# Macaron block: half feed-forward, Mamba selective scan, half feed-forward

A Trainium2 kernel in Tile, and a series of changes to it. Each change is traced through the code, then its result is given.

The kernel runs 16 chunks of 256 tokens through a selective scan and weaves the two half feed-forward layers in as background `Work` items that `do` issues between scan units. For each of 8 channel tiles and 4 state groups, `unit` forms the decay with an exponential on ScalarE, the input term on GpSimd and the scan on VectorE, and `add_up` sums over states on TensorE into `yps`. `head` and `rest` compute the step sizes `dd` two channel tiles at a time, `rows` copies them to DRAM and `spread` reads them back replicated into `rep`. Instructions that would make an engine wait are put in the list `deferred`; nonzero-cost Works count its entries down and `settle` empties it first in, first out. Tile pools with 1 to 15 slots hold the data, pinned instructions keep program order, and dependencies through tiles are tracked automatically.

## The inputs

The reference program's inputs, by name, type and shape:

~~~text
L0_attn_x: float32 [4, 1024, 512]
L0_attn_W_in: float32 [2048, 512]
L0_attn_conv_w: float32 [1024, 4]
L0_attn_conv_b: float32 [1024]
L0_attn_Wx: float32 [160, 1024]
L0_attn_dt_ln_w: float32 [128]
L0_attn_b_ln_w: float32 [16]
L0_attn_c_ln_w: float32 [16]
L0_attn_Wdt: float32 [1024, 128]
L0_attn_dt_bias: float32 [1024]
L0_attn_A: float32 [1024, 16]
L0_attn_D: float32 [1024]
L0_attn_Wout: float32 [512, 1024]
L0_ffn_gate_w: float32 [1408, 512]
L0_ffn_up_w: float32 [1408, 512]
L0_ffn_down_w: float32 [512, 1408]
L0_ffn_gate_s: float32 [1408]
L0_ffn_up_s: float32 [1408]
L0_ffn_down_s: float32 [512]
~~~

## The kernel

This version passes the check below.

~~~python
from contextlib import ExitStack
import concourse.bass as bass
import concourse.tile as tile
from concourse import mybir
from concourse.masks import make_identity
from concourse._compat import with_exitstack
F32 = mybir.dt.float32
AF = mybir.ActivationFunctionType
ALU = mybir.AluOpType
PSUM = bass.MemoryType.PSUM
P = 128
B, L, H = 4, 1024, 512
I, N, K, R = 1024, 16, 4, 128
INTER = 1408
EPS = 1e-5
KH = H // P
NI = I // P
NF = INTER // P
T = 256
J = T // P
CPB = L // T
NCS = B * CPB
Q = 32
S = P // Q
NS = N // S
BC = 2 * N
RO = R + BC
HEAD = 10
LEAD = 13
BEGUN = 7
THREE = (1, 3, 5, 8, 10, 12)
RING = 15
@with_exitstack
def macaron_kernel(ctx: ExitStack, tc: tile.TileContext, a: dict, out: bass.AP):
    nc = tc.nc
    const = ctx.enter_context(tc.tile_pool(name="const", bufs=1))
    small = ctx.enter_context(tc.tile_pool(name="small", bufs=4))
    p1 = ctx.enter_context(tc.tile_pool(name="p1", bufs=1))
    p2 = ctx.enter_context(tc.tile_pool(name="p2", bufs=2))
    p3 = ctx.enter_context(tc.tile_pool(name="p3", bufs=3))
    p4 = ctx.enter_context(tc.tile_pool(name="p4", bufs=4))
    p8 = ctx.enter_context(tc.tile_pool(name="p8", bufs=8))
    ring = ctx.enter_context(tc.tile_pool(name="ring", bufs=RING))
    dram = ctx.enter_context(tc.tile_pool(name="scratch", bufs=1, space=bass.MemoryType.DRAM))
    dram4 = ctx.enter_context(tc.tile_pool(name="scratch4", bufs=4, space=bass.MemoryType.DRAM))
    ps_a = ctx.enter_context(tc.tile_pool(name="ps_a", bufs=4, space=PSUM))
    ps_y = ctx.enter_context(tc.tile_pool(name="ps_y", bufs=1, space=PSUM))
    ps_m = ctx.enter_context(tc.tile_pool(name="ps_m", bufs=3, space=PSUM))
    yps = ps_y.tile([P, 2, T], F32, name="yps")
    ident = const.tile([P, P], F32, name="ident")
    make_identity(nc, ident)
    neg_half = const.tile([P, 4], F32, name="neg_half")
    nc.gpsimd.memset(neg_half, -0.5)
    fold = const.tile([P, Q], F32, name="fold")
    nc.vector.tensor_tensor(fold, ident[:, 0:Q], ident[:, Q : 2 * Q], ALU.add)
    for s in range(2, S):
        nc.vector.tensor_tensor(fold, fold, ident[:, s * Q : (s + 1) * Q], ALU.add)
    gate_s = const.tile([P, NF], F32, name="gate_s")
    up_s = const.tile([P, NF], F32, name="up_s")
    conv_w = const.tile([P, NI, K], F32, name="conv_w")
    conv_b = const.tile([P, NI], F32, name="conv_b")
    dt_b = const.tile([P, NI], F32, name="dt_b")
    d_w = const.tile([P, NI], F32, name="d_w")
    a_w = const.tile([P, NI * S, NS], F32, name="a_w")
    ln_w = const.tile([P, RO], F32, name="ln_w")
    ds2 = const.tile([P, H], F32, name="ds2")
    w_x = const.tile([P, NI, RO], F32, name="w_x")
    w_dt = const.tile([P, I], F32, name="w_dt")
    state = const.tile([P, NI * S, NS], F32, name="state")
    g_all = const.tile([P, NI, T], F32, name="g")
    back = const.tile([P, KH, K - 1], F32, name="back")
    def load_small():
        nc.scalar.dma_start(out=gate_s, in_=a["gate_s"])
        nc.scalar.dma_start(out=up_s, in_=a["up_s"])
        for t, n in ((conv_w, "conv_w"), (conv_b, "conv_b"), (dt_b, "dt_bias"), (d_w, "D"), (a_w, "A")):
            nc.scalar.dma_start(out=t, in_=a[n])
        for o, n, m in ((0, "dt_ln_w", R), (R, "b_ln_w", N), (R + N, "c_ln_w", N)):
            nc.scalar.dma_start(out=ln_w[:, o : o + m], in_=a[n].partition_broadcast(P))
        nc.scalar.dma_start(out=ds2, in_=a["down_s"].partition_broadcast(P))
        nc.vector.tensor_scalar(ds2, ds2, 0.5, None, ALU.mult)
    def load(**kw):
        return tc.keep_in_program_order(nc.sync.dma_start(**kw))
    def load_resident():
        load(out=w_x, in_=a["Wx"].rearrange("(k p) o -> p k o", p=P))
        load(out=w_dt, in_=a["Wdt"])
    class Work:
        def __init__(self, cost, vector, emit, blocks=(), until=None, settled=False):
            self.cost, self.vector, self.emit, self.settled = cost, vector, emit, settled
            self.blocks, self.until = blocks, until or self
    queue = []
    given, held = {}, {}
    def fetch():
        while queue and sum(map(len, held.values())) < LEAD:
            w = queue[0]
            got = given.setdefault(id(w), [])
            name, it = w.blocks[len(got)]
            t = ring.tile([P, H], F32, tag="w", name=f"w_{name}")
            load(out=t, in_=a[name][it])
            got.append(t)
            held.setdefault(id(w.until), []).append(t)
            if len(got) == len(w.blocks):
                queue.pop(0)
    stores = []
    def store(out, in_):
        stores.append([0, out, in_])
    def write(age=0):
        while stores and stores[0][0] >= age:
            _, out, in_ = stores.pop(0)
            load(out=out, in_=in_)
    pin = tc.keep_in_program_order
    deferred = []
    def defer(parts, emit):
        deferred.append([parts, emit])
    def passed(entries):
        for e in entries:
            e[0] -= 1
        while deferred and deferred[0][0] <= 0:
            deferred.pop(0)[1]()
    def settle():
        while deferred:
            deferred.pop(0)[1]()
    def do(w):
        if w.settled:
            settle()
        before = list(deferred) if w.cost else []
        if w.blocks:
            got = given.pop(id(w))
            assert len(got) == len(w.blocks)
            w.emit(got)
        else:
            w.emit()
        passed(before)
        held.pop(id(w), None)
        fetch()
        for x in stores:
            x[0] += 1
        write(2)
    NOTHING = Work(0, 0, lambda: None)
    def then(f, *args):
        return Work(0, 0, lambda: f(*args))
    def cols(t):
        return t.rearrange("p (k o) -> p k o", k=KH)
    x1 = [dram.tile([P, H], F32, name=f"x1_{r}") for r in range(B * L // P)]
    x2 = [dram.tile([P, H], F32, name=f"x2_{r}") for r in range(B * L // P)]
    def stats(src, name):
        stt = small.tile([P, nc.vector.BN_STATS_DIM], F32, tag="st", name=f"st{name}")
        mv = small.tile([P, nc.vector.BN_AGGR_DIM], F32, tag="mv", name=f"mv{name}")
        ve = small.tile([P, 1], F32, tag="ve", name=f"ve{name}")
        rs = small.tile([P, 1], F32, tag="rs", name=f"rs{name}")
        nb = small.tile([P, 1], F32, tag="nb", name=f"nb{name}")
        nc.vector.bn_stats(stt, src)
        nc.vector.bn_aggr(mv, stt)
        nc.gpsimd.tensor_scalar(ve, mv[:, 1:2], EPS, None, ALU.add)
        nc.gpsimd.tensor_tensor(rs, ve, neg_half[:, 0:1], ALU.pow)
        nc.gpsimd.tensor_scalar(nb, mv[:, 0:1], rs, -1.0, ALU.mult, ALU.mult)
        xn = p3.tile([P, H], F32, tag="xn", name=f"xn{name}")
        cell = [xn, lambda: pin(nc.scalar.activation(xn, src, AF.Identity, bias=nb, scale=rs))]
        defer(1, lambda: cell[1] and (cell[1](), cell.__setitem__(1, None)))
        return cell
    def flip(cell, dst, name, more=lambda: None):
        xn, norm = cell
        if norm:
            norm()
            cell[1] = None
        tp = ps_m.tile([P, KH, P], F32, tag="mm", name=f"tp{name}")
        for k in range(KH):
            nc.tensor.transpose(tp[:, k, :], xn[:, k * P : (k + 1) * P], ident)
        def out_of():
            pin(nc.scalar.copy(dst, tp))
            more()
        defer(1, out_of)
    class FFN:
        def __init__(self, name, tiles):
            self.name, self.tiles = name, tiles
            self.n = len(tiles) * P
            self.x = {}
        def load(self):
            if any(stage == 2 for stage, _ in self.tiles):
                settle()
                write()
            for t, (stage, r) in enumerate(self.tiles):
                if t in self.x:
                    continue
                x = self.x[t] = p8.tile([P, H], F32, tag="xf", name=f"xf{self.name}_{t}")
                load(out=x, in_=a["x"][r * P : (r + 1) * P, :] if stage == 1 else x2[r])
        def stats(self, t):
            return stats(self.x[t], f"f{self.name}_{t}")
        def flip(self, xn, t):
            if not hasattr(self, "xT"):
                self.xT = p1.tile([P, KH, 2 * T], F32, tag="fxT", name=f"fxT{self.name}")
            flip(xn, self.xT[:, :, t * P : (t + 1) * P], f"f{self.name}_{t}")
        def product(self, name, it, t):
            o = ps_m.tile([P, 2 * T], F32, tag="mm", name=f"{name}{self.name}_{it}")
            w = cols(t)
            for k in range(KH):
                nc.tensor.matmul(
                    o[:, : self.n], lhsT=w[:, k, :], rhs=self.xT[:, k, : self.n],
                    start=(k == 0), stop=(k == KH - 1),
                )
            return o[:, : self.n]
        def gate(self):
            self.done = 0
            def part(it):
                def emit(w):
                    if it == 0:
                        self.hd = p1.tile([P, NF, 2 * T], F32, tag="hd", name=f"hd{self.name}")
                    gp = self.product("gate_w", it, w[0])
                    nc.scalar.activation(
                        self.hd[:, it, : self.n], gp, AF.Copy, scale=gate_s[:, it : it + 1]
                    )
                    if it % 4 == 3 or it == NF - 1:
                        h = self.hd[:, self.done : it + 1, : self.n]
                        nc.scalar.activation(h, h, AF.Silu)
                        self.done = it + 1
                return Work(KH * self.n, 0, emit, [("gate_w", it)], settled=it == 0)
            return [part(it) for it in range(NF)]
        def up(self):
            def part(it):
                def emit(w):
                    up = self.product("up_w", it, w[0])
                    h = self.hd[:, it, : self.n]
                    nc.vector.scalar_tensor_tensor(h, up, up_s[:, it : it + 1], h, ALU.mult, ALU.mult)
                return Work(KH * self.n, self.n, emit, [("up_w", it)])
            return [part(it) for it in range(NF)]
        def down(self):
            wd = []
            def part(t):
                def emit(w=None):
                    wd.extend(w or [])
                    nm = f"{self.name}_{t}"
                    op = ps_m.tile([P, H], F32, tag="mm", name=f"fo{nm}")
                    for it in range(NF):
                        nc.tensor.matmul(
                            op, lhsT=self.hd[:, it, t * P : (t + 1) * P], rhs=wd[it],
                            start=(it == 0), stop=(it == NF - 1),
                        )
                    x = self.x[t]
                    tmp = p2.tile([P, H], F32, tag="tmp", name=f"tmp{nm}")
                    stage, r = self.tiles[t]
                    def scaled():
                        pin(nc.vector.tensor_tensor(tmp, op, ds2, ALU.mult))
                        defer(1, added)
                    def added():
                        pin(nc.gpsimd.tensor_tensor(x, x, tmp, ALU.add))
                        store(x1[r] if stage == 1 else out[r * P : (r + 1) * P, :], x)
                    defer(1, scaled)
                return Work(NF * H, H, emit, [("down_w", it) for it in range(NF)] if t == 0 else ())
            r = [part(t) for t in range(len(self.tiles))]
            r[0].until, r[0].settled = r[-1], True
            return r
    st = {k: {} for k in range(NCS)}
    def prep_load(k):
        settle()
        write()
        for j in range(J):
            x = st[k]["xi", j] = p4.tile([P, H], F32, tag="xi", name=f"xi{k}_{j}")
            load(out=x, in_=x1[k * J + j])
    def prep_stats(k, j):
        return stats(st[k]["xi", j], f"m{k}_{j}")
    def prep_flip(k, j, xn):
        if j == 0:
            st[k]["xnT"] = p1.tile([P, KH, K - 1 + T], F32, tag="xnT", name=f"mxT{k}")
        xnT = st[k]["xnT"]
        def edges():
            if j == 0 and k % CPB == 0:
                pin(nc.gpsimd.memset(xnT[:, :, 0 : K - 1], 0.0))
            elif j == 0:
                pin(nc.gpsimd.tensor_copy(xnT[:, :, 0 : K - 1], back))
            if j == J - 1:
                pin(nc.gpsimd.tensor_copy(back, xnT[:, :, T : T + K - 1]))
        o = K - 1 + j * P
        flip(xn, xnT[:, :, o : o + P], f"m{k}_{j}", edges)
    def prep_conv(k):
        def part(i):
            def emit(w):
                if i == 0:
                    st[k]["u"] = p2.tile([P, NI, T], F32, tag="u", name=f"u{k}")
                u = st[k]["u"]
                hp = ps_m.tile([P, 512], F32, tag="mm", name=f"hp{k}_{i}")
                w = cols(w[0])
                for kk in range(KH):
                    nc.tensor.matmul(
                        hp[:, : K - 1 + T], lhsT=w[:, kk, :], rhs=st[k]["xnT"][:, kk, :],
                        start=(kk == 0), stop=(kk == KH - 1),
                    )
                nc.scalar.activation(
                    u[:, i, :], hp[:, 0:T], AF.Identity,
                    bias=conv_b[:, i : i + 1], scale=conv_w[:, i, 0:1],
                )
                def taps():
                    for q in range(1, K):
                        pin(nc.vector.scalar_tensor_tensor(
                            u[:, i, :], hp[:, q : q + T], conv_w[:, i, q : q + 1], u[:, i, :],
                            ALU.mult, ALU.add,
                        ))
                    if i == NI - 1:
                        defer(1, lambda: pin(nc.scalar.activation(u, u, AF.Silu)))
                defer(1, taps)
            return Work(KH * T, 4 * T, emit, [("W_in", i)], settled=i == 0)
        return [part(i) for i in range(NI)]
    def prep_params(k):
        d = st[k]
        sn = [None] * J
        parts = ((0, R), (R, N), (R + N, N))
        def product(j):
            def emit():
                if j == 0:
                    d["sp"] = ps_m.tile([P, J, T], F32, tag="mm", name=f"sp{k}")
                sp = d["sp"]
                for i in range(NI):
                    nc.tensor.matmul(
                        sp[:, j, :RO], lhsT=d["u"][:, i, j * P : (j + 1) * P], rhs=w_x[:, i, :],
                        start=(i == 0), stop=(i == NI - 1),
                    )
                if j == J - 1:
                    scaled(sp)
            return Work(NI * RO, H, emit, settled=j == 0)
        def scaled(sp):
            todo = []
            for j in range(J):
                nm = f"{k}_{j}"
                sq = p1.tile([P, RO], F32, tag="sq", name=f"sq{nm}")
                ss = small.tile([P, 3], F32, tag="ss", name=f"ss{nm}")
                rr = small.tile([P, 3], F32, tag="rr", name=f"rr{nm}")
                sn[j] = p2.tile([P, RO], F32, tag="sn", name=f"sn{nm}")
                for q, (o, m) in enumerate(parts):
                    nc.scalar.activation(
                        sq[:, o : o + m], sp[:, j, o : o + m], AF.Square, accum_out=ss[:, q : q + 1]
                    )
                nc.gpsimd.tensor_scalar(ss[:, 0:1], ss[:, 0:1], 1.0 / R, EPS, ALU.mult, ALU.add)
                nc.gpsimd.tensor_scalar(ss[:, 1:3], ss[:, 1:3], 1.0 / N, EPS, ALU.mult, ALU.add)
                nc.gpsimd.tensor_tensor(rr, ss, neg_half[:, 0:3], ALU.pow)
                todo.append((j, rr))
            def weigh():
                for j, rr in todo:
                    for q, (o, m) in enumerate(parts):
                        pin(nc.vector.scalar_tensor_tensor(
                            sn[j][:, o : o + m], sp[:, j, o : o + m], rr[:, q : q + 1],
                            ln_w[:, o : o + m], ALU.mult, ALU.mult,
                        ))
            defer(1, weigh)
        def turn():
            tsT = d["tsT"] = p1.tile([P, T], F32, tag="tsT", name=f"tsT{k}")
            bcT = p1.tile([BC, T], F32, tag="bcT", name=f"bcT{k}")
            t1 = ps_m.tile([P, 2, T], F32, tag="mm", name=f"t1{k}")
            for j in range(J):
                c = slice(j * P, (j + 1) * P)
                nc.tensor.transpose(t1[:, 0, c], sn[j][:, 0:R], ident)
                nc.tensor.transpose(t1[0:BC, 1, c], sn[j][:, R:RO], ident)
            nc.vector.tensor_copy(tsT, t1[:, 0, :])
            nc.vector.tensor_copy(bcT, t1[0:BC, 1, :])
            row = dram4.tile([BC // S, S, T], F32, tag="bcd", name=f"bcd{k}")
            load(out=row.rearrange("g s t -> (g s) t"), in_=bcT)
            bc = d["bc"] = p2.tile([P, BC // S, T], F32, tag="bc", name=f"bc{k}")
            for s in range(S):
                load(
                    out=bc[s * Q : (s + 1) * Q],
                    in_=row[:, s, :].unsqueeze(0).to_broadcast([Q, BC // S, T]),
                )
            d["ready"] = True
        return [product(j) for j in range(J)] + [NOTHING, Work(2 * J * P, H, turn, settled=True)]
    def head(k, i):
        d = st[k]
        nm = f"{k}_{i}"
        dp = ps_m.tile([P, 2, T], F32, tag="mm", name=f"dp{nm}")
        z = p1.tile([P, 2, T], F32, tag="z", name=f"z{nm}")
        e = p1.tile([P, 2, T], F32, tag="e", name=f"e{nm}")
        lg = p1.tile([P, 2, T], F32, tag="lg", name=f"lg{nm}")
        dd = p2.tile([P, 2, 2, T], F32, tag="dd", name=f"dd{nm}")
        de = dd[:, :, 0, :]
        for q in range(2):
            nc.tensor.matmul(
                dp[:, q, :], lhsT=w_dt[:, (i + q) * P : (i + q + 1) * P], rhs=d["tsT"],
                start=True, stop=True,
            )
        for q in range(2):
            nc.scalar.activation(z[:, q, :], dp[:, q, :], AF.Abs, bias=dt_b[:, i + q : i + q + 1])
            nc.scalar.activation(dd[:, q, 0, :], dp[:, q, :], AF.Relu, bias=dt_b[:, i + q : i + q + 1])
        nc.scalar.activation(z, z, AF.Exp, scale=-1.0)
        nc.scalar.activation(lg, z, AF.Ln, bias=1.0)
        def rest():
            pin(nc.gpsimd.tensor_scalar(e, z, 1.0, 1.0, ALU.add, ALU.subtract))
            pin(nc.gpsimd.tensor_tensor(e, e, z, ALU.subtract))
            pin(nc.gpsimd.tensor_tensor(lg, lg, e, ALU.subtract))
            pin(nc.gpsimd.tensor_tensor(de, de, lg, ALU.add))
            pin(nc.gpsimd.tensor_tensor(dd[:, :, 1, :], de, d["u"][:, i : i + 2, :], ALU.mult))
        d["rest", i] = rest
        d["dd", i] = dd[:, 0]
        d["dd", i + 1] = dd[:, 1]
    def rest(k, i):
        st[k]["rest", i]()
    def rows(k, i):
        row = st[k]["row", i] = dram4.tile([S, Q, 2 * T], F32, tag="row", name=f"row{k}_{i}")
        load(out=row.rearrange("j p t -> (j p) t"), in_=st[k]["dd", i].rearrange("p a t -> p (a t)"))
    def spread(k, i):
        rep = st[k]["rep", i] = p2.tile([P, S, 2, T], F32, tag="rep", name=f"rep{k}_{i}")
        for s in range(S):
            load(
                out=rep[s * Q : (s + 1) * Q].rearrange("p j a t -> p j (a t)"),
                in_=st[k]["row", i].rearrange("j p t -> p j t"),
            )
    def gate(k):
        def part(i):
            def emit(w):
                assert k == 0 or ("gated", i) in st[k - 1]
                gp = ps_m.tile([P, 512], F32, tag="mm", name=f"gp{k}_{i}")
                w = cols(w[0])
                for kk in range(KH):
                    nc.tensor.matmul(
                        gp[:, :T], lhsT=w[:, kk, :], rhs=st[k]["xnT"][:, kk, K - 1 :],
                        start=(kk == 0), stop=(kk == KH - 1),
                    )
                nc.scalar.copy(g_all[:, i, :], gp[:, :T])
                if i == NI - 1:
                    nc.scalar.activation(g_all, g_all, AF.Silu)
            return Work(KH * T, 0, emit, [("W_in", NI + i)])
        return [part(i) for i in range(NI)]
    def unit(k, i, g):
        d = st[k]
        rep = d["rep", i]
        first, last = k % CPB == 0, k % CPB == CPB - 1
        nm = f"{k}_{i}_{g}"
        b0 = i * S
        if g == 0:
            d["yp"] = yps[:, i % 2, :]
        yp = d["yp"]
        pr = p3.tile([P, S, T], F32, tag="pr", name=f"pr{nm}")
        for h in range(0, S, 2):
            hs = slice(h, h + 2)
            da = ps_a.tile([P, 2, T], F32, tag="da", name=f"da{nm}_{h}")
            sb = p4.tile([P, 2, T], F32, tag="sb", name=f"sb{nm}_{h}")
            for j in range(2):
                nc.scalar.activation(
                    da[:, j, :], rep[:, h + j, 0, :], AF.Exp, scale=a_w[:, b0 + h + j, g : g + 1]
                )
            nc.gpsimd.tensor_tensor(
                sb, rep[:, hs, 1, :], d["bc"][:, g : g + 1, :].to_broadcast([P, 2, T]), ALU.mult
            )
            for j in range(2):
                nc.vector.tensor_tensor_scan(
                    da[:, j, :], da[:, j, :], sb[:, j, :],
                    0.0 if first else state[:, b0 + h + j, g : g + 1], ALU.mult, ALU.add,
                )
            if not last:
                nc.scalar.copy(state[:, b0 + h : b0 + h + 2, g : g + 1], da[:, :, T - 1 : T])
            nc.vector.tensor_tensor(
                pr[:, hs, :], da, d["bc"][:, NS + g : NS + g + 1, :].to_broadcast([P, 2, T]), ALU.mult
            )
        summed.append((k, i, g, yp, pr))
    summed = []
    def add_up():
        k, i, g, yp, pr = summed.pop(0)
        for j in range(S):
            nc.tensor.matmul(
                yp[j * Q : (j + 1) * Q, :], lhsT=fold, rhs=pr[:, j, :],
                start=(g == 0), stop=(g == NS - 1),
            )
        if g == NS - 1:
            u = st[k]["u"][:, i, :]
            nc.vector.scalar_tensor_tensor(u, u, d_w[:, i : i + 1], yp, ALU.mult, ALU.add)
    def gated(k, i):
        u = st[k]["u"][:, i, :]
        nc.gpsimd.tensor_tensor(u, u, g_all[:, i, :], ALU.mult)
        st[k]["gated", i] = True
    def tail_load(k):
        for j in range(J):
            x = st[k]["xo", j] = p4.tile([P, H], F32, tag="xi", name=f"xo{k}_{j}")
            load(out=x, in_=x1[k * J + j])
    def tail(k):
        wo = []
        def part(j):
            def emit(w=None):
                wo.extend(w or [])
                assert all(("gated", i) in st[k] for i in range(NI))
                x = st[k]["xo", j]
                op = ps_m.tile([P, H], F32, tag="mm", name=f"op{k}_{j}")
                for i in range(NI):
                    nc.tensor.matmul(
                        op, lhsT=st[k]["u"][:, i, j * P : (j + 1) * P], rhs=wo[i],
                        start=(i == 0), stop=(i == NI - 1),
                    )
                nc.vector.tensor_tensor(x, x, op, ALU.add)
                if k + 1 < NCS:
                    store(x2[k * J + j], x)
            return Work(NI * H, H, emit, [("Wout", i) for i in range(NI)] if j == 0 else (), settled=j == 0)
        r = [part(j) for j in range(J)]
        r[0].until = r[-1]
        return r
    def weave(xs, by):
        r = []
        for n, w in enumerate(xs):
            r.append(w)
            r += by[n : n + 1]
        return r, by[len(xs) :]
    def flips(f, prep):
        seq = [(f, t) for t in range(len(f.tiles))] if f else []
        if prep is not None:
            seq += [(None, j) for j in range(J)]
        xn = {}
        def begin(n):
            if n < len(seq):
                of, t = seq[n]
                xn[n] = of.stats(t) if of else prep_stats(prep, t)
        def start():
            begin(0)
            begin(1)
        def part(n):
            def emit():
                of, t = seq[n]
                if of:
                    of.flip(xn[n], t)
                else:
                    prep_flip(prep, t, xn[n])
                begin(n + 2)
            return Work(KH * P, H if n + 2 < len(seq) else 0, emit)
        return [Work(0, 2 * H, start)] + [part(n) for n in range(len(seq))]
    first = [(1, r) for r in range(J, NCS * J)]
    second = [(2, r) for r in range((NCS - 1) * J)]
    beside = {}
    for k in range(NCS):
        m = 3 if k in THREE else 4
        ones = min(len(first), 4 if k == 0 else 3 if k == 1 else 2)
        twos = m - ones
        beside[k] = [first.pop(0) for _ in range(ones)] + [second.pop(0) for _ in range(twos)]
        done_1 = NCS * J - len(first)
        assert done_1 >= min(NCS, k + 3) * J
        assert all(r < (k - 1) * J for stage, r in beside[k] if stage == 2)
    last = second + [(2, r) for r in range((NCS - 1) * J, NCS * J)]
    ffn = {k: FFN(k, beside[k]) for k in range(NCS)}
    def end_load():
        for j in range(J):
            end.x[len(end.tiles) - J + j] = st[NCS - 1]["xo", j]
        end.load()
    def background(k):
        f = ffn[k]
        if k == 0:
            down, turn, params = f.down(), flips(None, 1), prep_params(1)
            ready[k] = params[-1]
            return (
                weave(gate_0[BEGUN:] + f.up(), gate(0))[0] + down[:J]
                + [then(prep_load, 1), turn[0]] + weave(down[J:], turn[1:])[0] + [then(ffn[1].load)]
                + weave(prep_conv(1), flips(ffn[1], None))[0] + [NOTHING] + params
            )
        prep = k + 1 if k + 1 < NCS else None
        gates, out_of = gate(k), tail(k - 1)
        turn = flips(None, prep) if prep is not None else []
        conv = params = []
        if prep is not None:
            conv, params = prep_conv(prep), prep_params(prep)
            ready[k] = params[-1]
        parts = [then(tail_load, k - 1)]
        if prep is not None:
            parts.append(then(prep_load, k + 1))
        parts += turn[:1]
        p = [NOTHING] * 4 + gates + turn[1:] + out_of + conv
        tiles = f.gate() + f.up()
        p = [p[n : n + 2] for n in range(0, len(p), 2)]
        p += [[NOTHING]] * 4 + [[w] for w in params]
        turn = flips(ffn[k + 1], None) if k + 1 < NCS else []
        for n, w in enumerate(tiles):
            parts.append(w)
            for q in p[n : n + 1]:
                parts += q
            if n == len(tiles) - NF and k + 1 < NCS:
                parts.append(then(ffn[k + 1].load))
            if n == len(tiles) - NF and k + 1 == NCS:
                parts.append(then(tail_load, k))
                parts.append(then(end_load))
            if n == len(tiles) - 2:
                parts += turn[:1]
        w, turn = weave(turn[1:2] + f.down(), [NOTHING] + turn[2:])
        return parts + w + turn
    ready = {}
    start = FFN("p", [(1, r) for r in range(J)])
    down, gate_0 = start.down(), ffn[0].gate()
    turn_f, turn_m = flips(ffn[0], None), flips(None, 0)
    front = flips(start, None) + start.gate() + [then(load_resident)] + start.up()
    front += [down[0], turn_f[0], down[1], then(prep_load, 0)] + turn_f[1:] + [gate_0[0], gate_0[1]]
    front += [turn_m[0], gate_0[2]] + turn_m[1:] + prep_conv(0)
    front += weave(gate_0[3:BEGUN], prep_params(0))[0]
    beside_scan = [background(k) for k in range(NCS)]
    end = FFN("e", last)
    turn = flips(end, None)
    back_end = tail(NCS - 1) + turn + end.gate() + end.up() + end.down()
    for w in front + [w for b in beside_scan for w in b] + back_end:
        if w.blocks:
            queue.append(w)
    start.load()
    load_small()
    fetch()
    ffn[0].load()
    for w in front:
        do(w)
    head(0, 0)
    rest(0, 0)
    for i in range(2):
        rows(0, i)
        spread(0, i)
    head(0, 2)
    rest(0, 2)
    units = NI * NS
    unit_t, unit_v = 3 * T // 2, S * 3 * T
    for k in range(NCS):
        more = k + 1 < NCS
        parts, n, done, vector = list(beside_scan[k]), 0, 0, 0
        total = sum(w.cost for w in parts) + units * unit_t
        total_v = sum(w.vector for w in parts) + units * unit_v
        upto = parts.index(ready[k]) + 1 if more else 0
        length = len(parts)
        def step():
            w = parts.pop(0)
            do(w)
            return w.cost, w.vector
        def ahead(tiles):
            return k + (i + tiles) // NI, (i + tiles) % NI
        for i in range(NI):
            for g in range(NS):
                unit(k, i, g)
                if i == 0 and k:
                    gated(k - 1, NI - NS + g)
                if len(summed) > 1:
                    add_up()
                n += 1
                done, vector = done + unit_t, vector + unit_v
                while parts and (
                    done * total_v < vector * total
                    or (length - len(parts)) * (units - HEAD) < upto * min(n, units - HEAD)
                ):
                    c, v = step()
                    done, vector = done + c, vector + v
                k2, i2 = ahead(2)
                if i % 2 == 0 and g == 1 and k2 < NCS:
                    rows(k2, i2)
                    rows(k2, i2 + 1)
                k2, i2 = ahead(3)
                if i % 2 == 1 and g == 2 and k2 < NCS:
                    rest(k2, i2)
                if i % 2 == 1 and g == 1 and k2 < NCS:
                    while more and i2 == 0 and ready[k] in parts:
                        c, v = step()
                        done, vector = done + c, vector + v
                    head(k2, i2)
            k2, i2 = ahead(2)
            if k2 < NCS:
                spread(k2, i2)
            if i >= 4:
                gated(k, i - 4)
        add_up()
        if not more:
            for i in range(NI - NS, NI):
                gated(k, i)
        for w in parts:
            do(w)
    for w in back_end:
        do(w)
    settle()
    write()
def _blocks(w):
    o, h = w.shape
    return w.reshape(o // P, P, h // P, P).transpose(0, 3, 2, 1)
def _columns(v):
    v = v.reshape(-1, P, *v.shape[1:])
    return v.swapaxes(0, 1)
def _scan_blocks(v):
    v = v.reshape(I // Q, Q, NS, S)
    return v.transpose(3, 1, 0, 2).reshape(P, I // Q, NS)
_LAYOUTS = {
    "x": ("L0_attn_x", lambda v: v.reshape(B * L, H)),
    "W_in": ("L0_attn_W_in", _blocks),
    "conv_w": ("L0_attn_conv_w", _columns),
    "conv_b": ("L0_attn_conv_b", _columns),
    "Wx": ("L0_attn_Wx", lambda v: v.T),
    "dt_ln_w": ("L0_attn_dt_ln_w", lambda v: v),
    "b_ln_w": ("L0_attn_b_ln_w", lambda v: v),
    "c_ln_w": ("L0_attn_c_ln_w", lambda v: v),
    "Wdt": ("L0_attn_Wdt", lambda v: v.T),
    "dt_bias": ("L0_attn_dt_bias", _columns),
    "A": ("L0_attn_A", _scan_blocks),
    "D": ("L0_attn_D", _columns),
    "Wout": ("L0_attn_Wout", lambda v: v.T.reshape(NI, P, H)),
    "gate_w": ("L0_ffn_gate_w", _blocks),
    "up_w": ("L0_ffn_up_w", _blocks),
    "down_w": ("L0_ffn_down_w", lambda v: v.T.reshape(NF, P, H)),
    "gate_s": ("L0_ffn_gate_s", _columns),
    "up_s": ("L0_ffn_up_s", _columns),
    "down_s": ("L0_ffn_down_s", lambda v: v),
}
def kernel(**inputs):
    import numpy as np
    import concourse.bacc as bacc
    from concourse.bass_utils import run_bass_kernel_spmd
    nc = bacc.Bacc("TRN2", target_bir_lowering=False, num_devices=1)
    arrays, aps = {}, {}
    for name, (given, layout) in _LAYOUTS.items():
        v = np.ascontiguousarray(layout(np.asarray(inputs[given])))
        arrays[f"in_{name}_dram"] = v
        aps[name] = nc.dram_tensor(f"in_{name}_dram", v.shape, mybir.dt.from_np(v.dtype), kind="ExternalInput").ap()
    out = nc.dram_tensor("out_0_dram", (B * L, H), F32, kind="ExternalOutput").ap()
    with tile.TileContext(nc) as tc:
        macaron_kernel(tc, aps, out)
    r = run_bass_kernel_spmd(nc, [arrays], core_ids=[0])
    return r.results[0]["out_0_dram"].reshape(B, L, H)
~~~

## The check

Each version is built for the chip and then run in the instruction-level simulator with its race detector on. The run must end, and the outputs must be finite and agree with the reference within bounds. A version can fail by a data race (a PSUM bank conflict among them), a semaphore race, a deadlock, NaN or inf, wrong values, a read of memory that it has not written, or a refusal by the build. The simulator fills memory that was never written with NaN and refuses most reads of bytes that still belong to an earlier tile. Tile gives a tile its slot at its first write; tiles of one tag take their slots in the order in which the code first writes them, while other ready work may be reordered; a deadlock over slots is found when the kernel is built.

## Change 1, to the kernel above

~~~diff
--- before.py
+++ after.py
@@ -150,18 +150,22 @@
         nb = small.tile([P, 1], F32, tag="nb", name=f"nb{name}")
         nc.vector.bn_stats(stt, src)
         nc.vector.bn_aggr(mv, stt)
-        nc.gpsimd.tensor_scalar(ve, mv[:, 1:2], EPS, None, ALU.add)
-        nc.gpsimd.tensor_tensor(rs, ve, neg_half[:, 0:1], ALU.pow)
-        nc.gpsimd.tensor_scalar(nb, mv[:, 0:1], rs, -1.0, ALU.mult, ALU.mult)
         xn = p3.tile([P, H], F32, tag="xn", name=f"xn{name}")
-        cell = [xn, lambda: pin(nc.scalar.activation(xn, src, AF.Identity, bias=nb, scale=rs))]
-        defer(1, lambda: cell[1] and (cell[1](), cell.__setitem__(1, None)))
-        return cell
+        def roots():
+            pin(nc.gpsimd.tensor_scalar(ve, mv[:, 1:2], EPS, None, ALU.add))
+            pin(nc.gpsimd.tensor_tensor(rs, ve, neg_half[:, 0:1], ALU.pow))
+            pin(nc.gpsimd.tensor_scalar(nb, mv[:, 0:1], rs, -1.0, ALU.mult, ALU.mult))
+        left = [roots, lambda: pin(nc.scalar.activation(xn, src, AF.Identity, bias=nb, scale=rs))]
+        def more():
+            if left:
+                left.pop(0)()
+                defer(1, more)
+        defer(1, more)
+        return xn, left
     def flip(cell, dst, name, more=lambda: None):
-        xn, norm = cell
-        if norm:
-            norm()
-            cell[1] = None
+        xn, left = cell
+        while left:
+            left.pop(0)()
         tp = ps_m.tile([P, KH, P], F32, tag="mm", name=f"tp{name}")
         for k in range(KH):
             nc.tensor.transpose(tp[:, k, :], xn[:, k * P : (k + 1) * P], ident)
@@ -368,27 +372,36 @@
         lg = p1.tile([P, 2, T], F32, tag="lg", name=f"lg{nm}")
         dd = p2.tile([P, 2, 2, T], F32, tag="dd", name=f"dd{nm}")
         de = dd[:, :, 0, :]
-        for q in range(2):
-            nc.tensor.matmul(
-                dp[:, q, :], lhsT=w_dt[:, (i + q) * P : (i + q + 1) * P], rhs=d["tsT"],
-                start=True, stop=True,
-            )
-        for q in range(2):
-            nc.scalar.activation(z[:, q, :], dp[:, q, :], AF.Abs, bias=dt_b[:, i + q : i + q + 1])
-            nc.scalar.activation(dd[:, q, 0, :], dp[:, q, :], AF.Relu, bias=dt_b[:, i + q : i + q + 1])
-        nc.scalar.activation(z, z, AF.Exp, scale=-1.0)
-        nc.scalar.activation(lg, z, AF.Ln, bias=1.0)
-        def rest():
-            pin(nc.gpsimd.tensor_scalar(e, z, 1.0, 1.0, ALU.add, ALU.subtract))
+        def products():
+            for q in range(2):
+                nc.tensor.matmul(
+                    dp[:, q, :], lhsT=w_dt[:, (i + q) * P : (i + q + 1) * P], rhs=d["tsT"],
+                    start=True, stop=True,
+                )
+        def split():
+            for q in range(2):
+                b = dt_b[:, i + q : i + q + 1]
+                pin(nc.scalar.activation(z[:, q, :], dp[:, q, :], AF.Abs, bias=b))
+                pin(nc.scalar.activation(dd[:, q, 0, :], dp[:, q, :], AF.Relu, bias=b))
+        def logs():
+            pin(nc.scalar.activation(z, z, AF.Exp, scale=-1.0))
+            pin(nc.scalar.activation(lg, z, AF.Ln, bias=1.0))
+        def correct():
             pin(nc.gpsimd.tensor_tensor(e, e, z, ALU.subtract))
             pin(nc.gpsimd.tensor_tensor(lg, lg, e, ALU.subtract))
+        def complete():
             pin(nc.gpsimd.tensor_tensor(de, de, lg, ALU.add))
             pin(nc.gpsimd.tensor_tensor(dd[:, :, 1, :], de, d["u"][:, i : i + 2, :], ALU.mult))
-        d["rest", i] = rest
-        d["dd", i] = dd[:, 0]
-        d["dd", i + 1] = dd[:, 1]
-    def rest(k, i):
-        st[k]["rest", i]()
+            d["dd", i] = dd[:, 0]
+            d["dd", i + 1] = dd[:, 1]
+        return [
+            products,
+            split,
+            logs,
+            lambda: pin(nc.gpsimd.tensor_scalar(e, z, 1.0, 1.0, ALU.add, ALU.subtract)),
+            correct,
+            complete,
+        ]
     def rows(k, i):
         row = st[k]["row", i] = dram4.tile([S, Q, 2 * T], F32, tag="row", name=f"row{k}_{i}")
         load(out=row.rearrange("j p t -> (j p) t"), in_=st[k]["dd", i].rearrange("p a t -> p (a t)"))
@@ -443,6 +456,8 @@
                 )
             if not last:
                 nc.scalar.copy(state[:, b0 + h : b0 + h + 2, g : g + 1], da[:, :, T - 1 : T])
+            if chores:
+                chores.pop(0)()
             nc.vector.tensor_tensor(
                 pr[:, hs, :], da, d["bc"][:, NS + g : NS + g + 1, :].to_broadcast([P, 2, T]), ALU.mult
             )
@@ -460,7 +475,7 @@
             nc.vector.scalar_tensor_tensor(u, u, d_w[:, i : i + 1], yp, ALU.mult, ALU.add)
     def gated(k, i):
         u = st[k]["u"][:, i, :]
-        nc.gpsimd.tensor_tensor(u, u, g_all[:, i, :], ALU.mult)
+        pin(nc.gpsimd.tensor_tensor(u, u, g_all[:, i, :], ALU.mult))
         st[k]["gated", i] = True
     def tail_load(k):
         for j in range(J):
@@ -591,13 +606,15 @@
     ffn[0].load()
     for w in front:
         do(w)
-    head(0, 0)
-    rest(0, 0)
+    chores = head(0, 0)
+    while chores:
+        chores.pop(0)()
     for i in range(2):
         rows(0, i)
         spread(0, i)
-    head(0, 2)
-    rest(0, 2)
+    chores = head(0, 2)
+    while chores:
+        chores.pop(0)()
     units = NI * NS
     unit_t, unit_v = 3 * T // 2, S * 3 * T
     for k in range(NCS):
@@ -629,17 +646,17 @@
                     c, v = step()
                     done, vector = done + c, vector + v
                 k2, i2 = ahead(2)
-                if i % 2 == 0 and g == 1 and k2 < NCS:
+                if i % 2 == 0 and g == 2 and k2 < NCS:
+                    assert not chores
                     rows(k2, i2)
                     rows(k2, i2 + 1)
                 k2, i2 = ahead(3)
-                if i % 2 == 1 and g == 2 and k2 < NCS:
-                    rest(k2, i2)
                 if i % 2 == 1 and g == 1 and k2 < NCS:
                     while more and i2 == 0 and ready[k] in parts:
                         c, v = step()
                         done, vector = done + c, vector + v
-                    head(k2, i2)
+                    chores += head(k2, i2)
+                    chores.pop(0)()
             k2, i2 = ahead(2)
             if k2 < NCS:
                 spread(k2, i2)
~~~

The change defers the `stats` roots, splits `head` into `products` and five pinned chores that `unit` pops one per half, pins `gated`, and moves `rows` to `g == 2`. Two things are to be checked: whether the chore that completes `dd` is issued before `rows` reads it, and whether `flip` and `deferred` between them issue each entry of `left` once, in order, before the transposes read `xn`.

`head` returns six entries, and the loop's `chores.pop(0)()` runs `products` at odd `i`, `g == 1`, which leaves five. `unit` pops one entry per pass of `for h in range(0, S, 2)`, two per call. Unit (i, 2) issues `split` and `logs`, unit (i, 3) the `e` line and `correct`, and the first half of unit (i+1, 0) issues `complete`. `rows` runs after unit (i+1, 2) with `ahead(2)`, and (i+1)+2 is the i+3 that `head` was given. So it reads a finished `dd`, and `assert not chores` holds. The list outlives a chunk, so i = 7 behaves the same.

`left` holds `roots` and then the activation. `more` and `flip` both take entries only by `left.pop(0)()`, so each is issued once and `roots` goes first. `flip` runs `while left:` ahead of `nc.tensor.transpose`. A `more` that fires later finds the list empty and does not defer itself again, so `settle` ends. The transposes therefore read an `xn` written from finished `rs` and `nb`.

Verdict: it passes the check.

Result: the version passed the check.

## Change 2, to the kernel above

~~~diff
--- before.py
+++ after.py
@@ -591,8 +591,9 @@
     ffn[0].load()
     for w in front:
         do(w)
-    head(0, 0)
-    rest(0, 0)
+    chores = head(0, 0)
+    while chores:
+        chores.pop(0)()
     for i in range(2):
         rows(0, i)
         spread(0, i)
~~~

The change replaces the opening `head(0, 0)` and `rest(0, 0)` by a loop that pops chores from the value `head` returns. Two things are to be checked: whether the instructions that finish `dd` for (0, 0) are issued before `rows(0, 0)` reads it, and whether `head(0, 2)` can take the single slots of `z`, `e` and `lg` after the earlier tiles' last accesses.

`head` contains no `return` statement. It stores the closure under `d["rest", i] = rest`, sets the two `dd` entries and ends, so `chores` is `None` and the `while` loop makes no trip. Up to that point `dd` for (0, 0) has received two writes, the `AF.Relu` activations into `dd[:, q, 0, :]` for q = 0 and 1. The GpSimd lines that add `lg` into `de` and write `dd[:, :, 1, :]` stand inside `rest`, and the call `rest(0, 0)` is gone.

The next statement issued is `rows(0, 0)`. It copies `st[k]["dd", i]`, which is `dd[:, 0]`: 2 planes of T = 256 columns per partition. Plane 1 has no writer anywhere before this copy.

The slots are not what breaks. The last access of the first `z` is the `AF.Ln` activation, which is also the only access of the first `lg`, and the first `e` is never touched, so `head(0, 2)` can take all three. But `rows(0, 0)` comes earlier and reads 256 columns that were never written.

Verdict: it reads memory that it has not written, or goes out of bounds.

Result: the version read memory that it had not written, or went out of bounds.

~~~text
RuntimeError: Attempt to read data for sbuf tensor dd0_0_832 (id: 161) accessed memory that's partially uninitialized
~~~

## Change 3, on top of change 1

~~~diff
--- before.py
+++ after.py
@@ -150,22 +150,18 @@
         nb = small.tile([P, 1], F32, tag="nb", name=f"nb{name}")
         nc.vector.bn_stats(stt, src)
         nc.vector.bn_aggr(mv, stt)
+        nc.gpsimd.tensor_scalar(ve, mv[:, 1:2], EPS, None, ALU.add)
+        nc.gpsimd.tensor_tensor(rs, ve, neg_half[:, 0:1], ALU.pow)
+        nc.gpsimd.tensor_scalar(nb, mv[:, 0:1], rs, -1.0, ALU.mult, ALU.mult)
         xn = p3.tile([P, H], F32, tag="xn", name=f"xn{name}")
-        def roots():
-            pin(nc.gpsimd.tensor_scalar(ve, mv[:, 1:2], EPS, None, ALU.add))
-            pin(nc.gpsimd.tensor_tensor(rs, ve, neg_half[:, 0:1], ALU.pow))
-            pin(nc.gpsimd.tensor_scalar(nb, mv[:, 0:1], rs, -1.0, ALU.mult, ALU.mult))
-        left = [roots, lambda: pin(nc.scalar.activation(xn, src, AF.Identity, bias=nb, scale=rs))]
-        def more():
-            if left:
-                left.pop(0)()
-                defer(1, more)
-        defer(1, more)
-        return xn, left
+        cell = [xn, lambda: pin(nc.scalar.activation(xn, src, AF.Identity, bias=nb, scale=rs))]
+        defer(1, lambda: cell[1] and (cell[1](), cell.__setitem__(1, None)))
+        return cell
     def flip(cell, dst, name, more=lambda: None):
-        xn, left = cell
-        while left:
-            left.pop(0)()
+        xn, norm = cell
+        if norm:
+            norm()
+            cell[1] = None
         tp = ps_m.tile([P, KH, P], F32, tag="mm", name=f"tp{name}")
         for k in range(KH):
             nc.tensor.transpose(tp[:, k, :], xn[:, k * P : (k + 1) * P], ident)
@@ -354,14 +350,17 @@
             nc.vector.tensor_copy(tsT, t1[:, 0, :])
             nc.vector.tensor_copy(bcT, t1[0:BC, 1, :])
             row = dram4.tile([BC // S, S, T], F32, tag="bcd", name=f"bcd{k}")
-            load(out=row.rearrange("g s t -> (g s) t"), in_=bcT)
             bc = d["bc"] = p2.tile([P, BC // S, T], F32, tag="bc", name=f"bc{k}")
-            for s in range(S):
-                load(
-                    out=bc[s * Q : (s + 1) * Q],
-                    in_=row[:, s, :].unsqueeze(0).to_broadcast([Q, BC // S, T]),
-                )
-            d["ready"] = True
+            def out_of():
+                load(out=row.rearrange("g s t -> (g s) t"), in_=bcT)
+            def back_in():
+                for s in range(S):
+                    load(
+                        out=bc[s * Q : (s + 1) * Q],
+                        in_=row[:, s, :].unsqueeze(0).to_broadcast([Q, BC // S, T]),
+                    )
+            defer(2, out_of)
+            defer(3, back_in)
         return [product(j) for j in range(J)] + [NOTHING, Work(2 * J * P, H, turn, settled=True)]
     def head(k, i):
         d = st[k]
@@ -398,6 +397,9 @@
             products,
             split,
             logs,
+            lambda: None,
+            lambda: None,
+            lambda: None,
             lambda: pin(nc.gpsimd.tensor_scalar(e, z, 1.0, 1.0, ALU.add, ALU.subtract)),
             correct,
             complete,
@@ -606,6 +608,7 @@
     ffn[0].load()
     for w in front:
         do(w)
+    settle()
     chores = head(0, 0)
     while chores:
         chores.pop(0)()
@@ -624,6 +627,7 @@
         total_v = sum(w.vector for w in parts) + units * unit_v
         upto = parts.index(ready[k]) + 1 if more else 0
         length = len(parts)
+        settle()
         def step():
             w = parts.pop(0)
             do(w)
~~~

The change issues the `stats` roots at once again, defers the `bcT` store and the `bc` loads, adds three empty chores to `head`, and calls `settle()` before the first `head` and at each chunk's start. Two things are to be checked: whether the loads of `bc` are issued before any `unit` reads it, and whether all nine chores have run when `rows` reads `dd`.

`turn` queues `defer(2, out_of)` and `defer(3, back_in)`. For chunk 0, `turn` is the last Work of `front`, and the `settle()` ahead of `chores = head(0, 0)` pops both, in that order. For chunk k+1, the loop `while more and i2 == 0 and ready[k] in parts:` at i = 5, `g == 1` makes sure that `turn` has run inside chunk k. The `settle()` after `length = len(parts)` then loops until `deferred` is empty, whatever the counts. Both DMAs are thus issued before `unit(k, 0, 0)` reads `d["bc"]`. `bc` has 2 slots, and the tile it displaces was read by the units of the chunk before last.

`head` returns nine entries. `products` is popped at odd `i`, `g == 1`. Units (i, 2), (i, 3), (i+1, 0) and (i+1, 1) pop two each, eight in all, so `complete` is issued in the second half of (i+1, 1). `rows` follows unit (i+1, 2), where `assert not chores` holds and both planes of `dd` are written.

Verdict: it passes the check.

Result: the version passed the check.

## Change 4, on top of change 3

~~~diff
--- before.py
+++ after.py
@@ -350,17 +350,14 @@
             nc.vector.tensor_copy(tsT, t1[:, 0, :])
             nc.vector.tensor_copy(bcT, t1[0:BC, 1, :])
             row = dram4.tile([BC // S, S, T], F32, tag="bcd", name=f"bcd{k}")
+            load(out=row.rearrange("g s t -> (g s) t"), in_=bcT)
             bc = d["bc"] = p2.tile([P, BC // S, T], F32, tag="bc", name=f"bc{k}")
-            def out_of():
-                load(out=row.rearrange("g s t -> (g s) t"), in_=bcT)
-            def back_in():
-                for s in range(S):
-                    load(
-                        out=bc[s * Q : (s + 1) * Q],
-                        in_=row[:, s, :].unsqueeze(0).to_broadcast([Q, BC // S, T]),
-                    )
-            defer(2, out_of)
-            defer(3, back_in)
+            for s in range(S):
+                load(
+                    out=bc[s * Q : (s + 1) * Q],
+                    in_=row[:, s, :].unsqueeze(0).to_broadcast([Q, BC // S, T]),
+                )
+            d["ready"] = True
         return [product(j) for j in range(J)] + [NOTHING, Work(2 * J * P, H, turn, settled=True)]
     def head(k, i):
         d = st[k]
@@ -397,9 +394,6 @@
             products,
             split,
             logs,
-            lambda: None,
-            lambda: None,
-            lambda: None,
             lambda: pin(nc.gpsimd.tensor_scalar(e, z, 1.0, 1.0, ALU.add, ALU.subtract)),
             correct,
             complete,
@@ -608,7 +602,6 @@
     ffn[0].load()
     for w in front:
         do(w)
-    settle()
     chores = head(0, 0)
     while chores:
         chores.pop(0)()
@@ -627,7 +620,6 @@
         total_v = sum(w.vector for w in parts) + units * unit_v
         upto = parts.index(ready[k]) + 1 if more else 0
         length = len(parts)
-        settle()
         def step():
             w = parts.pop(0)
             do(w)
~~~

The change issues the `bcT` store and the `bc` loads inside `turn` again, drops the three empty chores from `head`, and removes both `settle()` calls around the scan. Two things are to be checked: whether everything still in `deferred` at a chunk's start is issued before its results are read, and whether the six remaining chores have all run when `rows` reads `dd`.

`turn` issues the store of `bcT` and the four loads of `bc` in its own body and defers nothing. It is the last Work of `front` and, through `[NOTHING] + params`, of chunk 0, and it is `settled=True`. So `deferred` is empty when chunks 0 and 1 begin. Later chunks can begin with entries left by `down` or `flip`: `scaled`, `added` or a copy into `xT`. Units read `rep`, `bc`, `state` and `a_w`, and none of those entries writes them. The activation over `u` was flushed by `product(0)`, which is settled. `prep_load` calls `settle()` and `write()` before loading, and in chunk 15, which has none, the Work of `gate` with `it == 0` is settled before it reads `xT`.

Six chores remain. One is popped at odd `i`, `g == 1`, then two each in units (i, 2) and (i, 3), which makes five. The first half of unit (i+1, 0) pops the sixth, `complete`. `rows` comes after unit (i+1, 2), so its assertion holds and `dd` is finished.

Verdict: it passes the check.

Result: the version passed the check.

## Change 5, on top of change 1

~~~diff
--- before.py
+++ after.py
@@ -354,14 +354,17 @@
             nc.vector.tensor_copy(tsT, t1[:, 0, :])
             nc.vector.tensor_copy(bcT, t1[0:BC, 1, :])
             row = dram4.tile([BC // S, S, T], F32, tag="bcd", name=f"bcd{k}")
-            load(out=row.rearrange("g s t -> (g s) t"), in_=bcT)
             bc = d["bc"] = p2.tile([P, BC // S, T], F32, tag="bc", name=f"bc{k}")
-            for s in range(S):
-                load(
-                    out=bc[s * Q : (s + 1) * Q],
-                    in_=row[:, s, :].unsqueeze(0).to_broadcast([Q, BC // S, T]),
-                )
-            d["ready"] = True
+            def out_of():
+                load(out=row.rearrange("g s t -> (g s) t"), in_=bcT)
+            def back_in():
+                for s in range(S):
+                    load(
+                        out=bc[s * Q : (s + 1) * Q],
+                        in_=row[:, s, :].unsqueeze(0).to_broadcast([Q, BC // S, T]),
+                    )
+            defer(2, out_of)
+            defer(3, back_in)
         return [product(j) for j in range(J)] + [NOTHING, Work(2 * J * P, H, turn, settled=True)]
     def head(k, i):
         d = st[k]
@@ -398,6 +401,9 @@
             products,
             split,
             logs,
+            lambda: None,
+            lambda: None,
+            lambda: None,
             lambda: pin(nc.gpsimd.tensor_scalar(e, z, 1.0, 1.0, ALU.add, ALU.subtract)),
             correct,
             complete,
@@ -606,6 +612,7 @@
     ffn[0].load()
     for w in front:
         do(w)
+    settle()
     chores = head(0, 0)
     while chores:
         chores.pop(0)()
@@ -624,6 +631,7 @@
         total_v = sum(w.vector for w in parts) + units * unit_v
         upto = parts.index(ready[k]) + 1 if more else 0
         length = len(parts)
+        settle()
         def step():
             w = parts.pop(0)
             do(w)
~~~

The change defers the `bcT` store and the `bc` loads out of `turn`, adds three empty chores to `head`, and calls `settle()` before the first `head` and at each chunk's start. Two things are to be checked: whether `bc` is loaded before any `unit` reads it, and whether the nine chores, popped twice per `unit`, have all run when `rows` reads `dd`.

After `turn`, `deferred` holds `out_of` with count 2 and `back_in` with count 3. In `front` no Work follows, and the `settle()` before `chores = head(0, 0)` issues both. In chunk k of the scan, `turn` for k+1 is `ready[k]`, forced out of `parts` by i = 5, `g == 1`. The `settle()` at the head of chunk k+1 empties the list before `unit(k + 1, 0, 0)`. A `more` entry met there defers itself only until `left` is empty, so the flush ends. `out_of` stands ahead of `back_in`. The Trainium skill (DMA: Bandwidth & Descriptors) says that a shared queue does not order a read after an earlier write; the tracked write and read of the tile `row` supply that wait.

`head` gives nine chores. The call itself is followed by one pop. Units (i, 2), (i, 3), (i+1, 0) and (i+1, 1) have two halves each and pop the other eight; the last is `complete`. `rows` is called after unit (i+1, 2), with `chores` empty and `dd[:, :, 1, :]` written.

Verdict: it passes the check.

Result: the version passed the check.

## Change 6, on top of change 5

~~~diff
--- before.py
+++ after.py
@@ -363,6 +363,7 @@
                         out=bc[s * Q : (s + 1) * Q],
                         in_=row[:, s, :].unsqueeze(0).to_broadcast([Q, BC // S, T]),
                     )
+                d["spread"] = True
             defer(2, out_of)
             defer(3, back_in)
         return [product(j) for j in range(J)] + [NOTHING, Work(2 * J * P, H, turn, settled=True)]
@@ -401,7 +402,6 @@
             products,
             split,
             logs,
-            lambda: None,
             lambda: None,
             lambda: None,
             lambda: pin(nc.gpsimd.tensor_scalar(e, z, 1.0, 1.0, ALU.add, ALU.subtract)),
@@ -631,7 +631,8 @@
         total_v = sum(w.vector for w in parts) + units * unit_v
         upto = parts.index(ready[k]) + 1 if more else 0
         length = len(parts)
-        settle()
+        if "spread" not in st[k]:
+            settle()
         def step():
             w = parts.pop(0)
             do(w)
@@ -654,8 +655,7 @@
                     c, v = step()
                     done, vector = done + c, vector + v
                 k2, i2 = ahead(2)
-                if i % 2 == 0 and g == 2 and k2 < NCS:
-                    assert not chores
+                if i % 2 == 0 and g == 1 and k2 < NCS:
                     rows(k2, i2)
                     rows(k2, i2 + 1)
                 k2, i2 = ahead(3)
~~~

The change removes one empty chore, moves `rows` to `g == 1` without its assertion, and calls `settle()` at a chunk's start only if `back_in` has not set `d["spread"]`. Two things are to be checked: whether `complete` has been issued for the pair whose `dd` `rows` reads, and whether `bc` is loaded before the chunk's first `unit` on either path.

`head` now returns eight entries: three working, two empty, three working. `products` goes at odd `i`, `g == 1`. Units (i, 2), (i, 3) and (i+1, 0) pop two each, which makes seven, and the first half of unit (i+1, 1) pops `complete`. In the loop body `unit(k, i, g)` stands above the `rows` calls, so at `g == 1` of the even index `complete` has already been issued, and `ahead(2)` names the pair that `ahead(3)` named one index earlier.

`back_in` sets `d["spread"]` after its four loads. Chunk 0 has it from the `settle()` before the first `head`. For chunk 1, `turn` is the last item that `background(0)` returns, so `back_in` is still queued, the key is absent, and `settle()` issues it. For chunks 2 to 15, `turn` stands in group 19 of `p` in the chunk before. The next three Works with a cost, `tiles[20]`, `tiles[21]` and a flip, take `back_in` from 3 to 0. On either path the loads precede the chunk's first `unit`. Other entries that a skipped flush leaves belong to `down` and `flip`; they write nothing that a `unit` reads, and `prep_load` or a settled `gate` flushes them.

Verdict: it passes the check.

Result: the version passed the check.

## Change 7, on top of change 5

~~~diff
--- before.py
+++ after.py
@@ -654,8 +654,7 @@
                     c, v = step()
                     done, vector = done + c, vector + v
                 k2, i2 = ahead(2)
-                if i % 2 == 0 and g == 2 and k2 < NCS:
-                    assert not chores
+                if i % 2 == 0 and g == 1 and k2 < NCS:
                     rows(k2, i2)
                     rows(k2, i2 + 1)
                 k2, i2 = ahead(3)
~~~

The change moves the two `rows` calls from `g == 2` to `g == 1` of even `i` and drops the assertion that `chores` is empty. Two things are to be checked: whether the last of the nine chores, `complete`, has been popped for that pair before `rows` reads `dd`, and whether the `row` tile that `spread` later reads is the one written for its own pair.

`head` at odd `i`, `g == 1` yields nine chores, and `products` is popped at once. The halves of units (i, 2), (i, 3) and (i+1, 0) take the next six: `split`, `logs`, three empty ones and the `e` line. Unit (i+1, 1) pops `correct` at h = 0 and `complete` at h = 2. In the same pass of the loop over `g`, the `rows` calls stand below `unit(k, i, g)`. At `g == 1` of the even index the ninth chore has therefore just been issued, and `dd` of that pair has both planes written. The dropped assertion would have held.

`rows` stores its tile under `st[k]["row", i]`, once for `i2` and once for `i2 + 1`. `spread` uses `ahead(2)` at the end of each index: the even index reads the first key, the next odd one the second. Both were set at the even index's `g == 1`. Two tiles are made per pair, each under its own key.

Verdict: it passes the check.

Result: the version passed the check.

## Change 8, on top of change 5

~~~diff
--- before.py
+++ after.py
@@ -631,7 +631,6 @@
         total_v = sum(w.vector for w in parts) + units * unit_v
         upto = parts.index(ready[k]) + 1 if more else 0
         length = len(parts)
-        settle()
         def step():
             w = parts.pop(0)
             do(w)
~~~

The change removes the `settle()` at the start of each chunk of the scan and keeps the one before the first `head`. Two things are to be checked: whether `back_in` is issued for every chunk before its first `unit` reads `bc`, and whether other entries left in `deferred` across a chunk boundary are issued before the tiles they write are read.

`turn` queues its DMAs without issuing them: `defer(2, out_of)` and `defer(3, back_in)`. Counts fall in `passed`, which only `do` calls, for Works with a cost. Chunk 0 is served by the `settle()` before `chores = head(0, 0)`. For chunk 1, `background(0)` returns a list ending in `[NOTHING] + params`, so `turn` is its last Work. `upto` equals the whole length, and by unit 22 of 32, at i = 5 and `g == 1`, `parts` is empty. No `do` follows in chunk 0, and the counts stay 2 and 3.

Chunk 1 opens with `unit(1, 0, 0)`, ahead of any `step()`. It multiplies by `d["bc"][:, g : g + 1, :]` while `back_in` is still in the list. The next flush is in `prep_load`, a background Work issued after this unit.

Other leftovers are harmless. At this boundary there are none, as `turn` is settled. Later ones belong to `down` and `flip`, and `prep_load` or a settled `gate` flushes them. The first unit of chunk 1 reads a `bc` tile that has never been written.

Verdict: it reads memory that it has not written, or goes out of bounds.

Result: the version read memory that it had not written, or went out of bounds.

~~~text
RuntimeError: Attempt to read data for sbuf tensor bc1_1979 (id: 342) accessed memory that's uninitialized
~~~
